# A change to a kernel

A Trainium2 kernel in raw Bass. Each change is traced through the code before it is run; then its result is given, and at the end why.

## The inputs

From the reference program:

~~~python
kernel_name = 'mk_gnn_resnorm_d2_gnn_r8_b1e5bc'
~~~

The reference program's inputs, by name, type and shape:

~~~text
x: float32 [6250, 128]
src: int32 [106250]
dst: int32 [106250]
edge_attr_64: float32 [106250, 64]
edge_weight: float32 [106250]
L0_gnn_w1: float32 [128, 128]
L0_gnn_w2: float32 [128, 128]
L0_gnn_a: float32 [1, 128]
L1_gnn_We1: float32 [64, 128]
L1_gnn_be1: float32 [128]
L1_gnn_We2: float32 [128, 128]
L1_gnn_be2: float32 [128]
L1_gnn_Wt: float32 [1, 128]
L1_gnn_bt: float32 [128]
L1_gnn_Wn1: float32 [256, 128]
L1_gnn_bn1: float32 [128]
L1_gnn_Wn2: float32 [128, 128]
L1_gnn_bn2: float32 [128]
~~~

## The kernel

This version passes the check below. Parts that the changes do not touch are left out, as marked.

~~~python
from contextlib import ExitStack
import concourse.bass as bass
from concourse import mybir
ALU = mybir.AluOpType
ACT = mybir.ActivationFunctionType
F32 = mybir.dt.float32
BF16 = mybir.dt.bfloat16
I32 = mybir.dt.int32
AX = mybir.AxisListType
P = 128
C = 128
NODES = 6250
EDGES = 106250
# ... lines 14 to 17 left out
NB = -(-NODES // P)
NCH = 7
NC = NB // NCH
QE = 512
NQ = -(-EDGES // QE)
# ... lines 23 to 25 left out
GQ, GT = 3, 12
NG = -(-NQ // GQ)
RG = 4
LASTQ = NQ - (NG - 1) * GQ
W = 64
NP = 6400
# ... lines 32 to 36 left out
BIG = float(2 ** 100)
EPS = 1e-5
NT = -(-EDGES // P)
UB = 4
NU = NB // UB
# ... lines 42 to 47 stand in the diff
def need(eng, sem, value):
    if is_int(value) and value <= 0:
        return
    eng.wait_ge(sem, value)
def build(nc, x, src, dst, attr, ew, w1, w2, a, We1, be1, We2, be2, Wt, bt, Wn1, bn1, Wn2, bn2,
          hi_d, y_d, rel_d, scan_d, max_d, sum_d, agg_d, out):
    with ExitStack() as ctx:
        def sb(name, shape, dt=F32):
            return ctx.enter_context(nc.sbuf_tensor(name, shape, dt))
        def sem(name):
            return ctx.enter_context(nc.semaphore(name))
        T = sb("T", [P, 2 * NB, 3, C], BF16)
        acc = sb("acc", [P, 2, NP])
# ... lines 61 to 63 left out
        oh = sb("oh", [P, GT * W])
# ... lines 65 to 79 left out
        baseR = sb("baseR", [1, NQ], I32)
# ... lines 81 to 85 left out
        iotaF = sb("iotaF", [P, W])
# ... lines 87 to 96 left out
        wN2 = sb("wN2", [P, C])
        bn1B = sb("bn1B", [P, C])
        bn2B = sb("bn2B", [P, C])
        st = sb("st", [P, NCH, 6])
        mv = sb("mv", [P, 2, NCH, 2])
        ve = sb("ve", [P, 2, NCH])
        sd = sb("sd", [P, 2, NCH])
        rs = sb("rs", [P, 2, NCH])
        nm = sb("nm", [P, 2, NCH])
        rd = sb("rd", [P, NCH, HEADS])
        TF = T[:, :, :, :].rearrange("p b k c -> p (b k c)").bitcast(F32)
# ... lines 108 to 118 left out
        small = msg[:, 2 * QE + 16:2 * QE + 48]
# ... lines 120 to 126 left out
        unusual = sb("unusual", [1, 1], I32)
# ... lines 128 to 142 left out
        X1 = TF[:, 0:NB * C].rearrange("p (b c) -> p b c", b=NB)
        T2 = TF[:, NB * C:3 * NB * C]
        CW = NCH * C
# ... lines 146 to 148 left out
        xs = chunk_buffers(2)
        yS = chunk_buffers(4)
        x1T = T2[:, 6 * CW:7 * CW]
        T3 = T2[:, 7 * CW:2 * NB * C]
        Yb = T3[:, 0:RB * QE].rearrange("p (r c) -> p r c", r=RB)
        ewB = T3[:, RB * QE:2 * RB * QE].rearrange("p (r c) -> p r c", r=RB)
        atB = T3[:, 2 * RB * QE:2 * RB * QE + RB * 4 * EC].rearrange("p (r c) -> p r c", r=RB)
        atS = msg[0:EC, 0:QE]
        r1S = msg[:, QE:2 * QE]
        twS = G[:, 0, 0:QE]
        efS = G[:, 0, QE:2 * QE]
        zS = G[:, 1, 0:QE]
# ... lines 161 to 166 stand in the diff
        s_w2 = sem("second_weights_loaded")
        s_col = sem("columns_loaded")
        s_x = [sem(f"x_loaded_{c}") for c in range(NC)]
# ... lines 170 to 174 left out
        s_row = sem("base_row_loaded")
# ... lines 176 to 222 left out
        s_m = {n: sem("mid_" + n) for n in ("gT", "dmax", "rd", "gat", "xs", "st", "mv", "ve", "sd", "rs", "nm",
                                            "x1", "xT", "xTc", "y", "ys", "cl")}
        s_mx = [sem(f"mid_x_loaded_{i}") for i in range(2)]
        s_yw = [sem(f"y_written_{i}") for i in range(2)]
        s_gy = [sem(f"y_gathered_{i}") for i in range(RB)]
        s_at = [sem(f"attributes_loaded_{i}") for i in range(RB)]
        s_ew = [sem(f"edge_weights_loaded_{i}") for i in range(RB)]
        s_b = {n: sem("edge_" + n) for n in ("at", "atc", "h1", "r1", "ef", "tw", "efs", "z", "zs", "h", "oh",
# ... lines 231 to 237 stand in the diff
        s_odd_s = sem("oddities_summed")
        s_pre = {"ones": s_oh, "base": s_exs, "dst": s_db[0], "rows": s_db[1], "fill": s_db[2], "tables": s_ds[0]}
        s_1 = {"turn": s_g[0][0], "idx": s_ds[1], "rows": s_g[0][1], "dc": s_g[0][2], "xt": s_g[1][0],
# ... lines 241 to 245 left out
               "back": s_g[3][1], "loaded": s_g[3][2], "t": s_ext}
        s_3 = {"table": s_ew[1], "turn": s_at[1], "idx": s_b["idx"], "rows": s_gy[0], "dc": s_at[2],
               "dt": s_at[3], "same": s_b["oh"], "at": s_at[0], "ew": s_ew[0], "t": s_b["at"],
               "tc": s_b["atc"], "h1": s_b["h1"], "r1": s_b["r1"], "ef": s_b["ef"], "tw": s_b["tw"],
               "efs": s_b["efs"], "z": s_b["z"], "zs": s_b["zs"], "h": s_b["h"], "sum": s_b["agg"],
               "new": s_b["acc"], "stored": s_gy[1], "back": s_ew[2], "loaded": s_ew[3], "bt": s_gy[2]}
        s_passed = {n: sem("waits_passed_" + n) for n in ("sp", "pool", "pe")}
        ctx.enter_context(nc.allow_non_contiguous_dma(reason="a few hundred words in all"))
        block = ctx.enter_context(nc.Block())
        def unit_of(unit, part, blocks):
            flat = T[:, :, :, :].rearrange("p b k c -> p b (k c)")
            if is_int(unit):
                return flat[:, 2 * UB * unit:2 * UB * unit + 2 * blocks:2, part * C:(part + 1) * C]
            return flat[:, bass.ds(2 * UB * unit, blocks, 2), part * C:(part + 1) * C]
        def passed(eng, name):
            eng.sem_inc(s_passed[name], 1)
        def quads(g):
            return LASTQ if is_int(g) and g == NG - 1 else GQ
        def run_steps(eng, step):
# ... lines 265 to 267 left out
            with eng.Fori(0, turns) as k:
# ... lines 269 to 272 left out
        def stage(g, lag):
            if is_int(g):
                return g - lag if 0 <= g - lag < NG else None
            return g - lag
        def later(q, lag):
            if is_int(q):
                return q - lag if 0 <= q - lag < NQ else None
            return q - lag
        def slot(r, k, lag):
            d = r - lag
# ... lines 283 to 294 stand in the diff
            for c in range(NC):
                b1 = min((c + 1) * NCH, FB)
                sp.dma_start(xN[:, c * NCH:b1, :],
                             x[c * NCH * P:b1 * P, :].rearrange("(b p) c -> p b c", p=P)).then_inc(s_x[c], 16)
            sp.wait_ge(s_fill, 6)
            sp.dma_start(xN[0:NODES - FB * P, FB, :], x[FB * P:NODES, :]).then_inc(s_x[NC - 1], 16)
            for u in range(NU + 1):
                b1 = min((u + 1) * UB, NB)
                sp.wait_ge(s_hic, u + 1)
                sp.dma_start(hi_d[u * UB * P:b1 * P, :].rearrange("(b p) c -> p b c", p=P),
                             hiS[:, u * UB:b1, :]).then_inc(s_hw, 16)
# ... lines 306 to 316 left out
            for b0, b1, units in ((0, 4 * UB, 4), (4 * UB, 8 * UB, 8), (8 * UB, NB, NU + 1)):
                sp.wait_ge(s_h3, units)
                sp.dma_start(T[0:W, 2 * b0 + 1:2 * b1:2, :, :], T[W:P, 2 * b0:2 * b1:2, :, :]).then_inc(s_odd, 16)
                first = max(b0 - 1, 0)
                sp.dma_start(T[W:P, 2 * first + 1:2 * b1 - 1:2, :, :],
                             T[0:W, 2 * first + 2:2 * b1:2, :, :]).then_inc(s_odd, 16)
            sp.wait_ge(s_sw, 16 * 6)
            sp.wait_ge(s_flag, 1)
            with sp.If(sp.value_load(unusual[0:1, 0:1], min_val=0, max_val=1) > 0):
# ... lines 326 to 332 left out
                with sp.Fori(0, NB) as b:
                    sp.wait_ge(s_2["back"], b + 1)
                    passed(sp, "sp")
                    sp.dma_start(oldR, sum_d[bass.ds(b * P, P), :]).then_inc(s_2["loaded"], 16)
                sp.wait_ge(s_2["back"], NB + 1)
            with sp.Else():
# ... lines 339 to 352 left out
                sp.wait_ge(s_acc, 2 * NQ)
            def load_x(c):
# ... lines 355 to 357 left out
                b1 = min((c + 1) * NCH, FB)
                if b1 < (c + 1) * NCH:
                    sp.dma_start(xc[c % 2][0:NODES - FB * P, NCH - 1, :], x[FB * P:NODES, :]).then_inc(s_mx[c % 2], 16)
                sp.dma_start(xc[c % 2][:, 0:b1 - c * NCH, :],
                             x[c * CW:b1 * P, :].rearrange("(b p) c -> p b c", p=P)).then_inc(s_mx[c % 2], 16)
            load_x(0)
            load_x(1)
            for c in range(NC):
                load_x(c + 2)
                sp.wait_ge(s_m["ys"], c + 1)
                sp.dma_start(y_d[c * CW:(c + 1) * CW, :].rearrange("(b p) c -> p b c", p=P),
                             yS[c % 2]).then_inc(s_yw[c % 2], 16)
            with sp.If(sp.value_load(unusual[0:1, 0:1], min_val=0, max_val=1) > 0):
                sp.wait_ge(s_m["cl"], 1)
                sp.dma_start(agg_d.rearrange("(p b) c -> p (b c)", p=P), accH[:, 0:NB * C]
                             ).then_inc(s_3["table"], 16)
                def load_tile(t, n):
                    sp.wait_ge(s_3["turn"], t + 1)
                    passed(sp, "sp")
                    sp.dma_start(at0[0:n, :], attr[bass.ds(t * P, n), :]).then_inc(s_3["at"], 16)
                    sp.dma_start(ew0[:, 0:n], ew[bass.ds(t * P, n)].rearrange("(o e) -> o e", o=1)
                                 .to_broadcast([P, n])).then_inc(s_3["ew"], 16)
                with sp.Fori(0, NT - 1) as t:
                    load_tile(t, P)
                load_tile(NT - 1, EDGES - (NT - 1) * P)
                sp.wait_ge(s_3["turn"], NT + 1)
                with sp.Fori(0, NB) as b:
# ... lines 385 to 390 stand in the diff
                    need(sp, s_b["tw"], q - RB + 1)
                    if not last:
                        sp.dma_start(atB[:, r, :].rearrange("p (t c) -> p t c", c=EC),
                                     attr[bass.ds(q * QE, QE), :].rearrange("(t p) c -> p t c", p=P)).then_inc(s_at[r], 16)
                        sp.dma_start(ewB[:, r, :], ew[bass.ds(q * QE, QE)].rearrange("(o e) -> o e", o=1)
                                     .to_broadcast([P, QE])).then_inc(s_ew[r], 16)
                        return
                    full = TAIL // P
                    e0 = q * QE
                    sp.wait_ge(s_b["cl"], 1)
                    sp.dma_start(atB[:, r, 0:full * EC].rearrange("p (t c) -> p t c", c=EC),
                                 attr[e0:e0 + full * P, :].rearrange("(t p) c -> p t c", p=P)).then_inc(s_at[r], 16)
                    sp.dma_start(atB[0:TAIL - full * P, r, full * EC:(full + 1) * EC],
# ... lines 404 to 425 stand in the diff
            pool.memset(down[:, :], 0.0).then_inc(s_c2, 1)
            pool.memset(up[:, :], 0.0).then_inc(s_c2, 1)
# ... lines 428 to 439 left out
            pool.dma_start(baseR[:, :], dst[0:(NQ - 1) * QE + 1:QE].rearrange("(p q) -> p q", p=1)).then_inc(s_row, 16)
# ... lines 441 to 447 left out
            pool.dma_start(wN2[:, :], Wn2).then_inc(s_col, 16)
            pool.dma_start(bn1B[:, :], bn1.rearrange("(o c) -> o c", o=1).to_broadcast([P, C])).then_inc(s_col, 16)
            pool.dma_start(bn2B[:, :], bn2.rearrange("(o c) -> o c", o=1).to_broadcast([P, C])).then_inc(s_col, 16)
            pool.wait_ge(s_flag, 1)
# ... lines 452 to 486 left out
            with pool.Else():
                def step(g, s, n):
# ... lines 489 to 494 left out
                    for t in range(quads(f) * 4):
                        pool.indirect_dma_start(
                            out=G[:, s, t * C:(t + 1) * C], out_offset=None, in_=hi_d[:, :],
                            in_offset=bass.IndirectOffsetOnAxis(ap=idx[:, s, t:t + 1], axis=0)).then_inc(s_g[s][t // 4], 16)
                run_steps(pool, step)
            pool.wait_ge(s_yw[0], 16 * ((NC + 1) // 2))
            pool.wait_ge(s_yw[1], 16 * (NC // 2))
# ... lines 502 to 541 left out
        def _(act):
# ... lines 543 to 558 left out
            def keep_hi(u):
                b0, b1 = u * UB, min((u + 1) * UB, NB)
# ... lines 561 to 571 left out
            def stage_idx(f, s):
                cnt = quads(f) * 4
                act.activation(idx[:, s, 0:cnt], IDX[:, bass.ds(f * GT, cnt)], ACT.Copy).then_inc(s_idx, 1)
# ... lines 575 to 577 left out
            def second_part(unit, r, blocks=UB):
                act.wait_ge(s_hr, unit + 1)
                act.activation(unit_of(unit, 1, blocks), hjr[:, r, 0:blocks, :], ACT.Copy).then_inc(s_h2, 1)
            def first_part(unit, r, blocks=UB):
                act.wait_ge(s_hh, unit + 1)
                act.activation(unit_of(unit, 0, blocks), HJ[r][:, 0:blocks * C].rearrange("p (b c) -> p b c", b=blocks),
                               ACT.Copy).then_inc(s_h1, 1)
# ... lines 585 to 596 left out
            act.wait_ge(s_flag, 1)
            with act.If(act.value_load(unusual[0:1, 0:1], min_val=0, max_val=1) > 0):
# ... lines 599 to 602 left out
                with act.Fori(0, NT) as t:
# ... lines 604 to 606 left out
                    act.activation(xRT, ps[0][:, 0:P], ACT.Copy).then_inc(s_1["xc"], 1)
                    act.wait_ge(s_1["u"], t + 1)
                    act.activation(u3, ps[2][:, 0:P], ACT.Copy, scale=0.3).then_inc(s_1["v"], 1)
                    act.wait_ge(s_1["log"], t + 1)
                    act.activation(LG[:, bass.ds(t * HEADS, HEADS)], ps[3][:, 0:HEADS], ACT.Copy).then_inc(s_1["lc"], 1)
# ... lines 612 to 616 left out
            with act.Else():
                def step(g, s, n):
                    f, b, p = stage(g, 0), stage(g, 1), stage(g, 2)
                    nq = quads(f) if f is not None else 0
                    def scaled(j):
# ... lines 622 to 625 left out
                        act.activation(V[:, j, :], U[j][:, :], ACT.Copy, scale=0.3).then_inc(s_v, 1)
                    scaled(0)
                    if p is not None:
                        act.wait_ge(s_ext, p + 1)
                        need(act, s_agg, GQ * p)
                        act.activation(EXs[:, :, 1:DC],
                                       EXp[:, HALO * HEADS:(HALO + GT) * HEADS].rearrange("p (t h) -> p t h", h=HEADS),
                                       ACT.Copy).then_inc(s_exs, 1)
# ... lines 634 to 642 left out
            def scale_rows(c, S, src_x, dst_x):
                act.wait_ge(S["nm"], c + 1)
                for i in range(NCH):
                    ins = act.activation(dst_x[:, i, :], src_x[:, i, :], ACT.Identity,
                                         bias=nm[:, c % 2, i:i + 1], scale=rs[:, c % 2, i:i + 1])
                ins.then_inc(S["x1"], 1)
            def deviation(c, S):
                act.wait_ge(S["ve"], c + 1)
                act.activation(sd[:, c % 2, :], ve[:, c % 2, :], ACT.Sqrt).then_inc(S["sd"], 1)
            for c in range(NC + 1):
                if c >= 1:
                    act.wait_ge(s_m["xT"], c)
                    need(act, s_m["y"], c - 1)
                    act.activation(x1T[:, 0:512], ps[2][:, :], ACT.Copy).then_inc(s_m["xTc"], 1)
                    act.activation(x1T[:, 512:CW], ps[3][:, 0:CW - 512], ACT.Copy).then_inc(s_m["xTc"], 1)
                if c < NC:
                    deviation(c, s_m)
                    scale_rows(c, s_m, xs[c % 2], X1[:, c * NCH:(c + 1) * NCH, :])
            with act.If(act.value_load(unusual[0:1, 0:1], min_val=0, max_val=1) > 0):
                with act.Fori(0, NT) as t:
                    act.wait_ge(s_3["turn"], t + 1)
                    act.activation(idx[:, 0, 0:1], IDX[:, bass.ds(t, 1)], ACT.Copy)
                    act.activation(idx[:, 0, 1:2], DSTi[:, bass.ds(t, 1)], ACT.Copy).then_inc(s_3["idx"], 1)
                    act.wait_ge(s_3["h1"], t + 1)
                    act.activation(r1T, ps[2][:, 0:P], ACT.Relu, bias=cols[:, 1:2]).then_inc(s_3["r1"], 1)
                    act.wait_ge(s_3["ew"], 16 * (t + 1))
# ... lines 669 to 680 stand in the diff
                        act.wait_ge(s_ew[rr], 16 * (kk + 1))
                        need(act, s_b["efs"], e)
                        act.activation(twS, ewB[:, rr, :], ACT.Sigmoid, bias=cols[:, 4:5],
                                       scale=cols[:, 3:4]).then_inc(s_b["tw"], 1)
                    if z is not None:
                        act.wait_ge(s_b["zs"], z + 1)
                        need(act, s_b["agg"], z)
                        act.activation(hS, zS, ACT.Relu).then_inc(s_b["h"], 1)
                        if not is_int(z) or z + RB < NQ:
                            stage_b(z + RB, (r - 3) % RB)
                    if h is not None:
# ... lines 692 to 702 stand in the diff
            def settled(ins):
                steps[0] += 1
                ins.then_inc(s_own, 1)
                dve.wait_ge(s_own, steps[0])
# ... lines 707 to 731 left out
            last = msg[:, 2 * QE:2 * QE + 2].unsqueeze(2)
# ... lines 733 to 735 left out
            dve.tensor_scalar(last, DR[:, :, QE - 1:QE], float(W - 1), None, ALU.is_gt)
            settled(dve.tensor_tensor(equal, D4[:, :, 0:QE:P], D4[:, :, P - 1:QE:P], ALU.is_equal))
            dve.scalar_tensor_tensor(out=odd[:, 3:5].unsqueeze(2), in0=D4[:, :, QE - 1:QE], scalar=float(NO_NODE),
                                     in1=last, op0=ALU.is_lt, op1=ALU.mult)
            settled(dve.scalar_tensor_tensor(out=odd[:, 5:13].rearrange("p (k t) -> p k t", k=2),
                                             in0=D4[:, :, 0:QE:P], scalar=float(NO_NODE), in1=equal,
                                             op0=ALU.is_lt, op1=ALU.mult))
            dve.tensor_reduce(odd[:, 13:14], odd[:, 0:13], AX.X, ALU.add).then_inc(s_odd_q, 1)
            dve.tensor_scalar(DS, DS, BIG, None, ALU.mult)
            settled(dve.tensor_scalar(B64i[:, :], D4i[:, :, 0], -W, None, ALU.bitwise_and))
            settled(dve.tensor_copy(B64[:, :], B64i[:, :]))
            for k in range(2):
# ... lines 748 to 754 stand in the diff
                dve.wait_ge(s_et, i + 1)
                dve.tensor_copy(to, ps[7][:, 0:4 * QK[k]].rearrange("p (j q) -> p j q", j=4)).then_inc(s_etc, 1)
            dve.wait_ge(s_col, 16 * 11)
            dve.tensor_scalar(Aw, mask[:, :], cols[:, 0:1], None, ALU.mult)
            dve.wait_ge(s_row, 16)
            settled(dve.tensor_scalar(tabR[:, :], baseR[:, :], -W, None, ALU.bitwise_and))
            dve.tensor_scalar(tabR[:, :], tabR[:, :], 3.0 * C / W, None, ALU.mult).then_inc(s_tab, 1)
            def remainder(unit, r, blocks=UB):
                dve.wait_ge(s_h1, unit + 1)
                hj = HJ[r][:, 0:blocks * C].rearrange("p (b c) -> p b c", b=blocks)
                dve.tensor_tensor(hjr[:, r, 0:blocks, :], hj, unit_of(unit, 0, blocks),
                                  ALU.subtract).then_inc(s_hr, 1)
            def third_part(unit, r, blocks=UB):
                dve.wait_ge(s_h2, unit + 1)
                dve.tensor_tensor(unit_of(unit, 2, blocks), hjr[:, r, 0:blocks, :], unit_of(unit, 1, blocks),
                                  ALU.subtract).then_inc(s_h3, 1)
# ... lines 771 to 784 left out
            dve.memset(acc[:, 0, :], 0.0).then_inc(s_zero, 1)
            dve.wait_ge(s_flag, 1)
            with dve.If(dve.value_load(unusual[0:1, 0:1], min_val=0, max_val=1) > 0):
                dve.memset(acc[:, 1, :], 0.0).then_inc(s_zero, 1)
                dve.memset(ones, 1.0).then_inc(s_pre["ones"], 1)
                dve.tensor_copy(baseF, baseR[:, :]).then_inc(s_pre["base"], 1)
# ... lines 791 to 799 left out
                def spread_destination(t, S):
                    dve.wait_ge(S["turn"], t + 1)
                    dve.tensor_copy(Dc, DSTf[:, bass.ds(t, 1)].to_broadcast([P, P])).then_inc(S["dc"], 1)
                    dve.wait_ge(S["dc"], t + 1)
                    dve.wait_ge(S["dt"], t + 1)
                with dve.Fori(0, NT) as t:
                    spread_destination(t, s_1)
                    dve.tensor_scalar(apart, ps[1][:, 0:P], Dc[:, 0:1], -BIG, ALU.not_equal,
                                      ALU.mult).then_inc(s_1["apart"], 1)
# ... lines 809 to 815 left out
                    for k in range(2):
                        ins = dve.tensor_tensor(LM[:, 4 * k:4 * k + 4, :],
# ... lines 818 to 821 left out
                    dve.tensor_reduce(mTile, LM, AX.X, ALU.max).then_inc(s_1["tm"], 1)
# ... lines 823 to 825 left out
                with dve.Fori(0, NT) as t:
# ... lines 827 to 829 left out
                    dve.tensor_tensor(less, LG[:, bass.ds(t * HEADS, HEADS)], mOld, ALU.subtract).then_inc(s_2["less"], 1)
                    dve.wait_ge(s_2["ex"], t + 1)
                    dve.tensor_tensor(R[:, 0:C].rearrange("p (h c) -> p h c", h=HEADS),
                                      hiT.rearrange("p (h c) -> p h c", h=HEADS),
                                      R[:, C + 1:C + DC].unsqueeze(2).to_broadcast([P, HEADS, HC]),
                                      ALU.mult).then_inc(s_2["r"], 1)
                    dve.wait_ge(s_2["sum"], t + 1)
                    dve.tensor_tensor(newR, ps[0][:, 0:C + DC], oldR, ALU.add).then_inc(s_2["new"], 1)
                dve.wait_ge(s_2["turn"], NT + 1)
                dve.sem_inc(s_2["back"], 1)
                with dve.Fori(0, NB) as b:
                    dve.wait_ge(s_2["t"], b + 1)
                    dve.tensor_copy(accH[:, bass.ds(b * P, P)], ps[0][:, 0:P])
                    dve.tensor_copy(accD[:, bass.ds(b * P, P)], ps[1][0:DC, 0:P]).then_inc(s_2["back"], 1)
                dve.wait_ge(s_2["back"], NB + 1)
            with dve.Else():
# ... lines 846 to 853 left out
                def step(g, s, n):
# ... lines 855 to 863 left out
                    def add(j):
# ... lines 865 to 909 left out
                    if b is not None:
                        dve.wait_ge(s_sh2, b + 1)
                        dve.tensor_tensor_scan(R4[0:BR, ::-1], link[:, bs, P:0:-1], R2[0:BR, ::-1], shp[0:BR, 1:2],
                                               ALU.add, ALU.max).then_inc(s_r4, 1)
                        dve.wait_ge(s_r4, b + 1)
                        need(dve, s_exp, b)
                        dve.tensor_tensor(XM[0:BR, :], logit, R4[0:BR, :], ALU.subtract).then_inc(s_xm, 1)
# ... lines 917 to 925 left out
                dve.wait_ge(s_acc, 2 * NQ)
            def moments(c, S):
                dve.wait_ge(S["xs"], c + 1)
                for i in range(NCH):
                    ins = dve.bn_stats(st[:, i, :], xs[c % 2][:, i, :])
                ins.then_inc(S["st"], 1)
                dve.wait_ge(S["st"], c + 1)
                need(dve, S["x1"], c - 1)
                for i in range(NCH):
                    ins = dve.bn_aggr(mv[:, c % 2, i, :], st[:, i, :])
                ins.then_inc(S["mv"], 1)
                dve.wait_ge(S["mv"], c + 1)
                dve.tensor_scalar(ve[:, c % 2, :], mv[:, c % 2, :, 1], EPS, None, ALU.add).then_inc(S["ve"], 1)
            def factors(c, S):
                dve.wait_ge(S["sd"], c + 1)
                dve.reciprocal(rs[:, c % 2, :], sd[:, c % 2, :]).then_inc(S["rs"], 1)
                dve.wait_ge(S["rs"], c + 1)
                dve.scalar_tensor_tensor(out=nm[:, c % 2, :], in0=mv[:, c % 2, :, 0], scalar=-1.0,
                                         in1=rs[:, c % 2, :], op0=ALU.mult, op1=ALU.mult).then_inc(S["nm"], 1)
            BANKS = ((0, 4), (4, NCH - 4))
            for c in range(NC + 2):
                if c < NC:
# ... lines 948 to 957 left out
                    for k, (b0, n) in enumerate(BANKS):
                        ins = dve.tensor_tensor(
# ... lines 960 to 965 left out
                    dve.wait_ge(s_mx[c % 2], 16 * (c // 2 + 1) + 16 * (c == NC - 1))
                    dve.tensor_tensor(xs[c % 2], xs[c % 2], xc[c % 2], ALU.add).then_inc(s_m["xs"], 1)
                    moments(c, s_m)
                if c >= 2:
                    dve.wait_ge(s_m["y"], c - 1)
                    need(dve, s_yw[c % 2], 16 * ((c - 2) // 2))
                    for k, (b0, n) in enumerate(BANKS):
                        ins = dve.tensor_tensor(yS[c % 2][:, b0:b0 + n, :],
# ... lines 974 to 978 left out
            def add_shares(b):
                dve.tensor_scalar(share, bn2B[:, :], count[:, bass.ds(b, 1)], None,
                                  ALU.mult).then_inc(s_share, 1)
                dve.wait_ge(s_share, b + 1)
                row = X1[:, bass.ds(b, 1), :].rearrange("p b c -> p (b c)")
                dve.scalar_tensor_tensor(out=row, in0=row, scalar=2.0, in1=share, op0=ALU.mult,
                                         op1=ALU.add).then_inc(s_x2, 1)
            dve.memset(accH, 0.0).then_inc(s_m["cl"], 1)
            dve.wait_ge(s_m["cl"], 1)
            with dve.If(dve.value_load(unusual[0:1, 0:1], min_val=0, max_val=1) > 0):
                with dve.Fori(0, NT) as t:
# ... lines 990 to 995 left out
                    dve.scalar_tensor_tensor(out=efT, in0=ps[3][:, 0:P], scalar=cols[:, 2:3], in1=twT,
                                             op0=ALU.add, op1=ALU.mult).then_inc(s_3["efs"], 1)
                    dve.wait_ge(s_3["z"], t + 1)
                    dve.wait_ge(s_3["rows"], 32 * (t + 1))
                    dve.tensor_tensor(zR, ps[4][:, 0:C], hiT, ALU.add).then_inc(s_3["zs"], 1)
                    dve.wait_ge(s_3["sum"], t + 1)
                    dve.tensor_tensor(newR[:, 0:C], ps[5][:, 0:C], oldR[:, 0:C], ALU.add).then_inc(s_3["new"], 1)
                with dve.Fori(0, NB) as b:
                    add_shares(b)
                    dve.wait_ge(s_x2, b + 1)
                dve.wait_ge(s_3["turn"], NT + 1)
                dve.sem_inc(s_3["back"], 1)
# ... lines 1008 to 1015 stand in the diff
                        dve.wait_ge(s_b["agg"], g4 + 1)
                        need(dve, s_b["acc"], g4)
                        base = dve.value_load(baseR[0:1, bass.ds(g4, 1)], min_val=0, max_val=NODES - 1)
                        w_ = accH[:, bass.ds(base, W)]
                        dve.tensor_tensor(w_, ps[4][:, 0:W], w_, ALU.add).then_inc(s_b["acc"], 1)
                    if z is not None:
                        rr, kk = slot(r, k, 3)
                        dve.wait_ge(s_gy[rr], 64 * (kk + 1))
                        dve.wait_ge(s_b["z"], z + 1)
                        need(dve, s_b["h"], z)
                        dve.tensor_tensor(zS, ps[3][:, :], Yb[:, rr, :], ALU.add).then_inc(s_b["zs"], 1)
                        need(dve, s_b["agg"], z)
                        dve.tensor_tensor(ohB.rearrange("p (t n) -> p t n", n=W),
                                          iotaF[:, :].unsqueeze(1).to_broadcast([P, 4, W]),
                                          R64[:, bass.ds(z * 4, 4)].unsqueeze(2).to_broadcast([P, 4, W]),
                                          ALU.is_equal).then_inc(s_b["oh"], 1)
                    if e is not None:
                        dve.wait_ge(s_b["ef"], e + 1)
                        dve.wait_ge(s_b["tw"], e + 1)
                        need(dve, s_b["z"], e)
                        dve.scalar_tensor_tensor(out=efS, in0=ps[2][:, :], scalar=cols[:, 2:3], in1=twS,
                                                 op0=ALU.add, op1=ALU.mult).then_inc(s_b["efs"], 1)
                    if t is not None:
                        dve.wait_ge(s_b["at"], t + 1)
                        need(dve, s_b["h1"], t)
# ... lines 1041 to 1064 stand in the diff
            def project(unit, banks, turns, half, copied, done):
                need(pe, copied, unit - turns + 1)
                for b in range(unit * UB, min((unit + 1) * UB, NB)):
# ... lines 1068 to 1077 left out
            for c in range(NC + 1):
                if c < NC:
                    pe.wait_ge(s_x[c], 16 * (1 + (c == NC - 1)))
# ... lines 1081 to 1090 left out
                if c == NC - 2:
                    pe.wait_ge(s_odd_q, 1)
                    pe.matmul(ps[7][0:1, 0:1], odd[:, 13:14], iotaF[:, 1:2], start=True, stop=True).then_inc(s_odd_s, 1)
                if c == NC - 1:
                    pe.wait_ge(s_sc, 1)
                    pe.wait_ge(s_flag, 1)
# ... lines 1097 to 1101 left out
            pe.wait_ge(s_flag, 1)
# ... lines 1103 to 1105 left out
            with pe.If(pe.value_load(unusual[0:1, 0:1], min_val=0, max_val=1) > 0):
                pe.wait_ge(s_pre["ones"], 1)
                pe.wait_ge(s_pre["base"], 1)
                pe.matmul(ps[0][:, 0:NQ], ones, baseF, start=True, stop=True).then_inc(s_pre["dst"], 1)
# ... lines 1110 to 1145 left out
            with pe.Else():
                def step(g, s, n):
# ... lines 1148 to 1178 left out
                    def logit(of, at, j, i):
                        t = 4 * j + i
                        tile = E[:, j, i * P:(i + 1) * P]
                        first = is_int(of) and of == 0
# ... lines 1183 to 1238 left out
                pe.wait_ge(s_acc, 2 * NQ)
            def bank(first, i):
                return ps[first + i // 4][:, (i % 4) * P:(i % 4 + 1) * P]
            for c in range(NC + 2):
                if c < NC:
                    need(pe, s_m["gat"], c)
                    for i in range(NCH):
                        n0 = (c * NCH + i) * P
# ... lines 1247 to 1255 left out
                if 1 <= c <= NC:
                    pe.wait_ge(s_m["x1"], c)
# ... lines 1258 to 1261 left out
            with pe.If(pe.value_load(unusual[0:1, 0:1], min_val=0, max_val=1) > 0):
                with pe.Fori(0, NT) as t:
# ... lines 1264 to 1271 left out
                    passed(pe, "pe")
                    pe.matmul(ps[3][:, 0:P], wE2[:, :], r1T, start=True, stop=True).then_inc(s_3["ef"], 1)
                    pe.wait_ge(s_3["efs"], t + 1)
                    passed(pe, "pe")
# ... lines 1276 to 1278 left out
                    passed(pe, "pe")
                    pe.matmul(ps[5][:, 0:C], same, hR, start=True, stop=True).then_inc(s_3["sum"], 1)
                with pe.Fori(0, NB) as b:
                    pe.wait_ge(s_3["loaded"], 16 * (b + 1))
# ... lines 1283 to 1290 stand in the diff
                        pe.wait_ge(s_b["oh"], g4 + 1)
                        need(pe, s_b["acc"], g4)
                        for i in range(4):
                            ins = pe.matmul(ps[4][:, 0:W], hS[:, i * C:(i + 1) * C], ohB[:, i * W:(i + 1) * W],
                                            start=(i == 0), stop=(i == 3))
                        ins.then_inc(s_b["agg"], 1)
                    if z is not None:
                        pe.wait_ge(s_b["efs"], z + 1)
                        need(pe, s_b["zs"], z)
                        for i in range(4):
                            ins = pe.matmul(ps[3][:, i * C:(i + 1) * C], efS[:, i * P:(i + 1) * P], wN1[:, 1, :],
                                            start=True, stop=True)
                        ins.then_inc(s_b["z"], 1)
                    if e is not None:
                        pe.wait_ge(s_b["r1"], e + 1)
                        need(pe, s_b["efs"], e)
                        pe.matmul(ps[2][:, :], wE2[:, :], r1S, start=True, stop=True).then_inc(s_b["ef"], 1)
                    if h is not None:
                        pe.wait_ge(s_b["atc"], h + 1)
                        need(pe, s_b["r1"], h)
                        pe.matmul(ps[1][:, :], wE1[:, :], atS, start=True, stop=True).then_inc(s_b["h1"], 1)
                    if t is not None:
                        last = is_int(t) and t == NQ - 1
                        pe.wait_ge(s_at[r], 16 * (k + 1) + 16 * last)
                        need(pe, s_b["atc"], t)
                        passed(pe, "pe")
                        for i in range(4):
# ... lines 1318 to 1330 stand in the diff
        "L1_gnn_Wn2", "L1_gnn_bn2"]
def kernel(**inputs):
    import numpy as np
# ... lines 1334 to 1352 left out
~~~

## The check

Each version is built for the chip and then run in the instruction-level simulator with its race detector on. The run must end, and the outputs must be finite and agree with the reference within bounds. A version can fail by a data race, a semaphore race, a deadlock, NaN or inf, wrong values, a read of memory that it has not written, or a refusal by the build. The simulator fills memory that was never written with NaN and refuses most reads of bytes that still belong to an earlier tile.

## Change 1, to the kernel above

~~~diff
--- before.py
+++ after.py
@@ -42,6 +42,9 @@
 HR = 3
 RB = 4
 assert NQ // RB - 3 == NB and NU * UB + 1 == NB and NU % HR == 0 and NU % 4 == 0
+LAG = 7
+NEWTON = 11
+LOOPED = NQ // RB + 1 - LAG
 assert NCH * NC == NB and NQ % RB == 0 and 16 <= QF < QK[1] <= P
 def is_int(v):
     return isinstance(v, int)
@@ -161,6 +164,8 @@
         hS = G[:, 1, QE:2 * QE]
         ohB = G[:, 2, 0:4 * W]
         accH = acc[:, 0, :]
+        xF, aF, yF = xs[0][:, 0, :], xs[0][:, 1, :], yS[0][:, 0, :]
+        rest = NB - LOOPED
         accD = acc[0:DC, 1, :]
         ps = [ctx.enter_context(nc.psum_tensor(f"ps{i}", [P, 512], F32)) for i in range(8)]
         s_w = sem("weights_loaded")
@@ -231,7 +236,7 @@
                                              "agg", "acc", "idx", "cl")}
         s_share = sem("shares_ready")
         s_x2 = sem("shares_added")
-        s_f = {n: sem("last_" + n) for n in ("o", "xs", "st", "mv", "ve", "sd", "rs", "nm", "x1")}
+        s_f = {n: sem("last_" + n) for n in ("copy", "nr", "o", "xs", "st", "mv", "ve", "sd", "rs", "nm", "x1")}
         s_out = [sem(f"output_written_{i}") for i in range(2)]
         s_flag = sem("edges_judged")
         s_odd_q = sem("oddities_found")
@@ -283,12 +288,15 @@
             return d % RB, k + d // RB
         def run_edges(eng, edge):
             for q in range(2 * RB):
-                edge(q, q % RB, q // RB)
-            with eng.Fori(2, NQ // RB - 1) as k:
+                edge(q, q % RB, q // RB, None)
+            with eng.Fori(2, LAG) as k:
                 for r in range(RB):
-                    edge(k * RB + r, r, k)
+                    edge(k * RB + r, r, k, None)
+            with eng.Fori(LAG, NQ // RB - 1) as k:
+                for r in range(RB):
+                    edge(k * RB + r, r, k, k - LAG)
             for q in range(NQ - RB, NQ + 4):
-                edge(q, q % RB, q // RB)
+                edge(q, q % RB, q // RB, q // RB - LAG)
         @block.sync
         def _(sp):
             FB = NB - 1
@@ -385,6 +393,15 @@
                     sp.wait_ge(s_3["back"], b + 1)
                     passed(sp, "sp")
                     sp.dma_start(oldR[:, 0:C], agg_d[bass.ds(b * P, P), :]).then_inc(s_3["loaded"], 16)
+                for c in range(NC):
+                    sp.wait_ge(s_f["x1"], c + 1)
+                    b1 = min((c + 1) * NCH, FB)
+                    sp.dma_start(out[c * CW:b1 * P, :].rearrange("(b p) c -> p b c", p=P),
+                                 yS[c % 2][:, 0:b1 - c * NCH, :]).then_inc(s_out[c % 2], 16)
+                last = yS[(NC - 1) % 2]
+                sp.dma_start(out[FB * P:NODES, :], last[0:NODES - FB * P, NCH - 1, :]).then_inc(s_out[(NC - 1) % 2], 16)
+                sp.wait_ge(s_out[0], 16 * ((NC + 1) // 2 + NC % 2))
+                sp.wait_ge(s_out[1], 16 * (NC // 2 + 1 - NC % 2))
             with sp.Else():
                 def load(q, r, last=False):
                     need(sp, s_b["at"], q - RB + 1)
@@ -404,22 +421,29 @@
                                  attr[e0 + full * P:EDGES, :]).then_inc(s_at[r], 16)
                     sp.dma_start(ewB[:, r, 0:TAIL], ew[e0:EDGES].rearrange("(o e) -> o e", o=1)
                                  .to_broadcast([P, TAIL])).then_inc(s_ew[r], 16)
+                def store(m):
+                    sp.wait_ge(s_f["x1"], m + 1)
+                    sp.dma_start(out[bass.ds(m * P, P), :], yF).then_inc(s_out[0], 16)
                 for q in range(RB):
                     load(q, q)
-                with sp.Fori(0, NQ // RB - 2) as k:
+                with sp.Fori(0, LAG + 1) as k:
                     for r in range(RB):
                         load(k * RB + RB + r, r)
+                with sp.Fori(LAG + 1, NQ // RB - 2) as k:
+                    for r in range(RB):
+                        load(k * RB + RB + r, r)
+                    store(k - LAG - 1)
                 for q in range(NQ - RB, NQ):
                     load(q, q % RB, q == NQ - 1)
-            for c in range(NC):
-                sp.wait_ge(s_f["x1"], c + 1)
-                b1 = min((c + 1) * NCH, FB)
-                sp.dma_start(out[c * CW:b1 * P, :].rearrange("(b p) c -> p b c", p=P),
-                             yS[c % 2][:, 0:b1 - c * NCH, :]).then_inc(s_out[c % 2], 16)
-            last = yS[(NC - 1) % 2]
-            sp.dma_start(out[FB * P:NODES, :], last[0:NODES - FB * P, NCH - 1, :]).then_inc(s_out[(NC - 1) % 2], 16)
-            sp.wait_ge(s_out[0], 16 * ((NC + 1) // 2 + NC % 2))
-            sp.wait_ge(s_out[1], 16 * (NC // 2 + 1 - NC % 2))
+                for m in range(NQ // RB - 3 - LAG, LOOPED):
+                    store(m)
+                sp.wait_ge(s_f["x1"], LOOPED + 1)
+                b0 = LOOPED * P
+                sp.dma_start(out[b0:FB * P, :].rearrange("(b p) c -> p b c", p=P), yS[1][:, 0:rest - 1, :]
+                             ).then_inc(s_out[1], 16)
+                sp.dma_start(out[FB * P:NODES, :], yS[1][0:NODES - FB * P, rest - 1, :]).then_inc(s_out[1], 16)
+                sp.wait_ge(s_out[0], 16 * LOOPED)
+                sp.wait_ge(s_out[1], 32)
         @block.gpsimd
         def _(pool):
             pool.memset(ident[:, :], 0.0).then_inc(s_c2, 1)
@@ -669,12 +693,16 @@
                     act.activation(twT, ew0, ACT.Sigmoid, bias=cols[:, 4:5], scale=cols[:, 3:4]).then_inc(s_3["tw"], 1)
                     act.wait_ge(s_3["zs"], t + 1)
                     act.activation(hR, zR, ACT.Relu).then_inc(s_3["h"], 1)
+                for c in range(NC):
+                    deviation(c, s_f)
+                    need(act, s_out[c % 2], 16 * (c // 2))
+                    scale_rows(c, s_f, xs[c % 2], yS[c % 2])
             with act.Else():
                 def stage_b(q, r):
                     act.activation(idx[:, r, 0:4], IDX[:, bass.ds(q * 4, 4)], ACT.Copy).then_inc(s_b["idx"], 1)
                 for q in range(RB):
                     stage_b(q, q)
-                def edge(q, r, k):
+                def edge(q, r, k, m):
                     z, e, h = later(q, 3), later(q, 2), later(q, 1)
                     if e is not None:
                         rr, kk = slot(r, k, 2)
@@ -692,11 +720,11 @@
                         act.wait_ge(s_b["h1"], h + 1)
                         need(act, s_b["ef"], h)
                         act.activation(r1S, ps[1][:, :], ACT.Relu, bias=cols[:, 1:2]).then_inc(s_b["r1"], 1)
+                    if r == 1 and m is not None and (not is_int(m) or m < LOOPED):
+                        act.wait_ge(s_b["acc"], (m + LAG - 1) * RB)
+                        need(act, s_f["o"], m)
+                        act.activation(aF, accH[:, bass.ds(m * P, P)], ACT.Copy).then_inc(s_f["copy"], 1)
                 run_edges(act, edge)
-            for c in range(NC):
-                deviation(c, s_f)
-                need(act, s_out[c % 2], 16 * (c // 2))
-                scale_rows(c, s_f, xs[c % 2], yS[c % 2])
         @block.vector
         def _(dve):
             steps = [0]
@@ -748,7 +776,15 @@
                 ins = dve.tensor_scalar(D128[:, k, :], D4[:, k, :], B64[:, k:k + 1], None, ALU.subtract)
             ins.then_inc(s_p, 1)
             dve.wait_ge(s_odd_s, 1)
-            dve.tensor_scalar(unusual[:, :], ps[7][0:1, 0:1], 1.0, None, ALU.min).then_inc(s_flag, 1)
+            dve.wait_ge(s_row, 16)
+            late = small[0:1, 24:26]
+            first = oh[0:1, 2 * P:2 * P + LOOPED]
+            ahead = oh[0:1, 3 * P:3 * P + LOOPED]
+            settled(dve.tensor_scalar(first, iotaF[0:1, 0:LOOPED], float(P), float(P), ALU.mult, ALU.add))
+            settled(dve.tensor_tensor(ahead, first, baseR[0:1, (LAG - 1) * RB:(LAG - 1 + LOOPED) * RB:RB], ALU.is_gt))
+            settled(dve.tensor_reduce(late[:, 0:1], ahead, AX.X, ALU.add))
+            settled(dve.tensor_tensor(late[:, 1:2], late[:, 0:1], ps[7][0:1, 0:1], ALU.add))
+            dve.tensor_scalar(unusual[:, :], late[:, 1:2], 1.0, None, ALU.min).then_inc(s_flag, 1)
             for i in range(4):
                 lst, k = i // 2, i % 2
                 to = (IDX, R64)[lst][:, k * P * 4:(k * P + QK[k]) * 4].rearrange("p (q j) -> p j q", j=4)
@@ -1008,8 +1044,54 @@
                 with dve.Fori(0, NB) as b:
                     dve.wait_ge(s_3["bt"], b + 1)
                     dve.tensor_copy(accH[:, bass.ds(b * P, P)], ps[0][:, 0:P]).then_inc(s_3["back"], 1)
+                for c in range(NC):
+                    dve.wait_ge(s_f["o"], c + 1)
+                    need(dve, s_f["x1"], c - 1)
+                    for k, (b0, n) in enumerate(BANKS):
+                        ins = dve.tensor_tensor(
+                            xs[c % 2][:, b0:b0 + n, :].rearrange("p b c -> p (b c)"),
+                            X1[:, c * NCH + b0:c * NCH + b0 + n, :].rearrange("p b c -> p (b c)"),
+                            ps[2 * (c % 2) + k][:, 0:n * C], ALU.add)
+                    ins.then_inc(s_f["xs"], 1)
+                    moments(c, s_f)
+                    factors(c, s_f)
             with dve.Else():
-                def edge(q, r, k):
+                def finish(m, n, o, x1, xf, yf):
+                    dve.wait_ge(s_f["o"], m + 1)
+                    dve.tensor_tensor(xf, x1, o, ALU.add).then_inc(s_f["xs"], 1)
+                    dve.wait_ge(s_f["xs"], m + 1)
+                    for i in range(n):
+                        ins = dve.bn_stats(st[:, i, :], xf[:, i * C:(i + 1) * C])
+                    ins.then_inc(s_f["st"], 1)
+                def scale(m, n):
+                    dve.wait_ge(s_f["st"], m + 1)
+                    for i in range(n):
+                        ins = dve.bn_aggr(mv[:, 0, i, :], st[:, i, :])
+                    ins.then_inc(s_f["mv"], 1)
+                    dve.wait_ge(s_f["mv"], m + 1)
+                    v, y, t = ve[:, 0, 0:n], rs[:, 0, 0:n], sd[:, 0, 0:n]
+                    left = [0]
+                    def seen(ins):
+                        left[0] += 1
+                        ins.then_inc(s_f["nr"], 1)
+                        dve.wait_ge(s_f["nr"], NEWTON * m + left[0])
+                    seen(dve.tensor_scalar(v, mv[:, 0, 0:n, 1], EPS, None, ALU.add))
+                    seen(dve.tensor_scalar(t.bitcast(I32), v.bitcast(I32), 1, None, ALU.arith_shift_right))
+                    seen(dve.tensor_scalar(y.bitcast(I32), t.bitcast(I32), -1.0, float(0x5f3759df), ALU.mult, ALU.add))
+                    for i in range(3):
+                        seen(dve.tensor_tensor(t, y, y, ALU.mult))
+                        seen(dve.scalar_tensor_tensor(out=t, in0=t, scalar=-0.5, in1=v, op0=ALU.mult, op1=ALU.mult))
+                        ins = dve.scalar_tensor_tensor(out=y, in0=t, scalar=1.5, in1=y, op0=ALU.add, op1=ALU.mult)
+                        if i < 2:
+                            seen(ins)
+                    ins.then_inc(s_f["rs"], 1)
+                def normalise(m, n, xf, yf):
+                    dve.wait_ge(s_f["rs"], m + 1)
+                    for i in range(n):
+                        ins = dve.tensor_scalar(yf[:, i * C:(i + 1) * C], xf[:, i * C:(i + 1) * C], mv[:, 0, i, 0:1],
+                                                rs[:, 0, i:i + 1], ALU.subtract, ALU.mult)
+                    ins.then_inc(s_f["x1"], 1)
+                def edge(q, r, k, m):
                     g4, z, e = later(q, 4), later(q, 3), later(q, 2)
                     t = later(q, 0)
                     if g4 is not None:
@@ -1041,24 +1123,24 @@
                         dve.tensor_copy(atS, ps[0][0:EC, :]).then_inc(s_b["atc"], 1)
                     if not is_int(q) and r == 0:
                         add_shares(k - 2)
+                    if m is not None and (not is_int(m) or m < LOOPED):
+                        if r == 2:
+                            dve.wait_ge(s_x2, m + 1)
+                            finish(m, 1, ps[5][:, 0:C], X1[:, bass.ds(m, 1), :].rearrange("p b c -> p (b c)"), xF, yF)
+                        if r == 3:
+                            scale(m, 1)
+                            need(dve, s_out[0], 16 * m)
+                            normalise(m, 1, xF, yF)
                     if is_int(q) and q == NQ - 2:
                         dve.wait_ge(s_b["tw"], NQ - RB)
                         dve.memset(atB[:, RB - 1, :], 0.0)
                         dve.memset(ewB[:, RB - 1, :], 0.0).then_inc(s_b["cl"], 1)
                 run_edges(dve, edge)
-            dve.wait_ge(s_x2, NB)
-            for c in range(NC + 1):
-                if c < NC:
-                    dve.wait_ge(s_f["o"], c + 1)
-                    need(dve, s_f["x1"], c - 1)
-                    for k, (b0, n) in enumerate(BANKS):
-                        ins = dve.tensor_tensor(
-                            xs[c % 2][:, b0:b0 + n, :].rearrange("p b c -> p (b c)"),
-                            X1[:, c * NCH + b0:c * NCH + b0 + n, :].rearrange("p b c -> p (b c)"),
-                            ps[2 * (c % 2) + k][:, 0:n * C], ALU.add)
-                    ins.then_inc(s_f["xs"], 1)
-                    moments(c, s_f)
-                    factors(c, s_f)
+                xr, yr = (v[:, 0:rest, :].rearrange("p b c -> p (b c)") for v in (xs[1], yS[1]))
+                dve.wait_ge(s_x2, NB)
+                finish(LOOPED, rest, ps[6][:, 0:rest * C], X1[:, LOOPED:NB, :].rearrange("p b c -> p (b c)"), xr, yr)
+                scale(LOOPED, rest)
+                normalise(LOOPED, rest, xr, yr)
         @block.tensor
         def _(pe):
             pe.wait_ge(s_c, 4)
@@ -1283,8 +1365,14 @@
                     passed(pe, "pe")
                     pe.transpose(ps[0][:, 0:P], oldR[:, 0:C], ident[:, :]).then_inc(s_3["bt"], 1)
                 pe.wait_ge(s_3["back"], NB + 1)
+                for c in range(NC):
+                    need(pe, s_f["xs"], c - 1)
+                    for i in range(NCH):
+                        n0 = (c * NCH + i) * P
+                        ins = pe.matmul(bank(2 * (c % 2), i), accH[:, n0:n0 + P], wN2[:, :], start=True, stop=True)
+                    ins.then_inc(s_f["o"], 1)
             with pe.Else():
-                def edge(q, r, k):
+                def edge(q, r, k, m):
                     g4, z, e, h, t = (later(q, lag) for lag in (4, 3, 2, 1, 0))
                     if g4 is not None:
                         pe.wait_ge(s_b["h"], g4 + 1)
@@ -1318,13 +1406,15 @@
                             ins = pe.transpose(ps[0][0:EC, i * P:(i + 1) * P], atB[:, r, i * EC:(i + 1) * EC],
                                                ident[:, :])
                         ins.then_inc(s_b["at"], 1)
+                    if r == 1 and m is not None and (not is_int(m) or m < LOOPED):
+                        pe.wait_ge(s_f["copy"], m + 1)
+                        need(pe, s_f["xs"], m)
+                        pe.matmul(ps[5][:, 0:C], aF, wN2[:, :], start=True, stop=True).then_inc(s_f["o"], 1)
                 run_edges(pe, edge)
                 pe.wait_ge(s_b["acc"], NQ)
-            for c in range(NC):
-                need(pe, s_f["xs"], c - 1)
-                for i in range(NCH):
-                    n0 = (c * NCH + i) * P
-                    ins = pe.matmul(bank(2 * (c % 2), i), accH[:, n0:n0 + P], wN2[:, :], start=True, stop=True)
+                for i in range(rest):
+                    n0 = (LOOPED + i) * P
+                    ins = pe.matmul(ps[6][:, i * C:(i + 1) * C], accH[:, n0:n0 + P], wN2[:, :], start=True, stop=True)
                 ins.then_inc(s_f["o"], 1)
 _INS = ["x", "src", "dst", "edge_attr_64", "edge_weight", "L0_gnn_w1", "L0_gnn_w2", "L0_gnn_a", "L1_gnn_We1",
         "L1_gnn_be1", "L1_gnn_We2", "L1_gnn_be2", "L1_gnn_Wt", "L1_gnn_bt", "L1_gnn_Wn1", "L1_gnn_bn1",
~~~

### Trace

1. Hunks in order.
- Constants: `LAG = 7`, `NEWTON = 11`, `LOOPED`. NB = 49, NQ = 208, NQ//RB = 52, so LOOPED = 46.
- Views: `xF`, `aF` are blocks 0 and 1 of `xs[0]`, `yF` is block 0 of `yS[0]`, `rest` = 3.
- `s_f` gains "copy" and "nr".
- `run_edges`: two loops, k = 2..6 with m None, k = 7..50 with m = 0..43; the tail gives m = 44 (q 204..207) and 45 (q 208..211).
- SP: old stores move into the If; the Else gains `store(m)` from `yF` on `s_out[0]` and two `yS[1]` stores on `s_out[1]`.
- ACT: the old tail moves into the If; the Else copies `accH` into `aF`.
- DVE: the new flag uses `small`, `oh`, `iotaF`, `baseR`, `ps[7]`. The old tail moves into the If; `finish`, `scale`, `normalise` use `ps[5]`, `ps[6]`, `st`, `mv`, `ve`, `rs`, `sd`.
- PE: the old tail moves into the If; new matmuls write `ps[5]` and `ps[6]`.

2. Which branch runs? The test is `128(m+1) > baseR[24+4m]`. The slice 24:208:4 has 46 entries, and `iotaF[0:1, 0:46]` lies within W = 64. With destinations sorted and evenly spread (17 edges a node), `baseR[q]` is about 30.1q, or 723 + 120.5m. At m = 0: 128 against 723. At m = 45: 5888 against about 6144. No entry fires, so the Else runs on such inputs; their generator is left out.

3. Flag instructions. Each goes through `settled`, and `baseR` is read after `dve.wait_ge(s_row, 16)`. The last add has one PSUM input, on partition 0 like its SBUF input. All addresses are static, since `late`, `first` and `ahead` use Python integers. Other users of `small[24:26]` and `oh[256:430]`, and the writer of `iotaF`, are left out.

4. Does ACT's copy race with DVE on `accH`? The copy of block m waits `s_b["acc"] >= (m+6)*4`, so quads 0..4m+23 are added. Later adds write `accH[:, bass.ds(base, W)]` from `baseR[4m+24]` upward, which the flag puts at or above 128(m+1): the bytes are disjoint. At m = 0 ACT stands in edge 29 and needs acc 24, given by DVE in edge 27 (g4 = 23). At m = 45 it needs 204, given in edge 207.

5. `aF` and `ps[5]`. ACT overwrites `aF` after `s_f["o"] >= m`, the end of the previous matmul. PE reads it after "copy" >= m+1 and writes `ps[5]` after "xs" >= m, DVE's previous read. DVE reads after "o" >= m+1. The printed Else edges use only `ps[0..4]`. The stationary operand `aF` is static, which is what a copy out of a register-addressed `accH` supplies.

6. Can these waits cycle? In edge 29, PE waits on the copy, which ACT issues after its `h1 >= 29` wait, met earlier in PE's edge 29. DVE edge 30 waits "o" 1 from PE edge 29. PE edge 33 needs "xs" 1 from DVE edge 30. Every wait points to an earlier point, so no cycle forms.

7. `s_x2`. `add_shares(k - 2)` runs at r == 0 for k = 2..50, blocks 0..48, across both loops. `finish(m)` at k = m+7 waits m+1 while the count is m+6. In the tail it waits 45, 46 and 49 against 49.

8. `xF`, `st`, `mv` on DVE. `finish(m)` writes `xF`, last read by `normalise(m-1)`, with no wait on "x1" by DVE. These are same-engine write-after-read cases. Here the `yF` store chain and waits lie between. Every read-after-write has a wait: "xs", "st", "mv", "nr", "rs". In `normalise`, `mv` was written before the "mv" wait and `rs` before the "rs" wait.

9. `nr` count. Three `seen` calls, then 3 + 3 + 2 in the loop, give 11 = NEWTON. At m = 0 the waits are 1..11, at m = 20 221..231, at m = 46 507..517. Each wait follows its own increment on one engine.

10. Newton values. `t = bits(v) >> 1`, then `y = -t + 0x5f3759df` into an int32 view. The ALU computes in fp32, so the seed loses its bits below about 2^7 of 2^23 mantissa steps, a relative 1e-5. Each step gives t = -0.5·y²·v and y = (t + 1.5)·y. From 3.4% error, three steps reach about 1e-6 or better. `(x - mean) * rs` equals the old `x*rs + nm`. The shift has int32 on both sides; whether the builder takes the immediate `1` for it is not shown, though `bitwise_and` with `-W` has the same form.

11. `yF` and `s_out[0]`. `normalise(m)` waits `16*m`, all earlier stores. `store(m)` waits "x1" >= m+1, so one store is in flight at a time. SP covers m = 0..41 (k = 8..49), then `range(42, 46)`: 46 stores, matching `16 * LOOPED`. Loads run q = 0..3, 4..35, 36..203, then 204..207.

12. SP order. `store(0)` follows loads 36..39; load 39 needs at >= 36 (PE edge 35) and tw >= 36 (ACT edge 37). ACT edge 37 needs PE edge 36's `h1` and earlier DVE edges up to 36. DVE edge 35 holds `need(dve, s_out[0], 16 * m)` with m = 1, which is `store(0)`.

13. That needs tracing exactly. Load 39 waits `tw >= 39-4+1 = 36`, the increment for e = 35, issued in ACT edge 37. Before it stands `need(act, s_b["efs"], 35)`, the increment for e = 34, issued in DVE edge 36. DVE reaches edge 36 only after edge 35 (k = 8, r = 3, m = 1), where it waits `s_out[0] >= 16`. The only increment of `s_out[0]` to 16 is `store(0)`, issued by SP at the end of trip k = 8, after `load(8*4+4+3 = 39, 3)`. The chain closes: SP waits on ACT edge 37, ACT on DVE edge 36, DVE on SP's store. Check of indices: `Fori(LAG + 1, ...)` starts at k = 8, loads 36..39, and `store(k - LAG - 1)` = store(0). For engines, m = k - LAG gives m = 1 at k = 8, q = 32..35. The cycle is real and depends on no timing.

14. Remaining places. The final block waits: PE `acc >= 208` before `ps[6]` (384 columns, one bank), DVE "o" >= 47, SP "x1" >= 47 with two stores giving 32. Rows 5888..6143 and 106 tail rows complete the output. In the If branch the removed `dve.wait_ge(s_x2, NB)` is covered by the per-block wait in the `add_shares` loop. Removed blocks take their "o", "x1", "sd", "nm", `s_out` waits into the If unchanged.

15. Weighing. The cycle of step 13 is certain on every schedule of the Else branch, at DVE edge 35. Accesses before it are ordered by the printed lines in steps 3 to 11. A refusal of the shift or a clash in the unseen scratch users would come earlier but is not shown. The run is forecast to stop in a deadlock.

Verdict before the run: it deadlocks (chance of passing: 6 in 100).

### Result

The version deadlocked.

~~~text
DeadlockException: Deadlock detected!
simulate(): machine quiescent with 5 timeline(s) still parked — deadlock:
  Core 0: ACT waits for DVE, DVE waits for SP, SP waits for ACT.
  The program has branches, so an instruction said to be still to come may never run.
  Core 0: ACT is stuck at I-2344 (RegisterAlu, just before kernel.py:716): edge_zs (Sem221) is 33 and must be >= 34. DVE I-5291 (TensorTensor, kernel.py:1108) adds 1 on each pass of its loop, and DVE is stuck in that loop at I-5517; 10 more instructions would add to it.
  Core 0: DVE is stuck at I-5517 (EventSemaphore, just before kernel.py:1091): output_written_0 (Sem241) is 0 and must be >= 16. SP I-521 (DMACopy, kernel.py:426) would add 16, but comes 6 instructions after I-9388, where SP is stuck; 4 more instructions would add to it.
  Core 0: SP is stuck at I-9388 (FusedRegOps, just before kernel.py:410): edge_tw (Sem218) is 35 and must be >= 36. ACT I-2341 (Activation, kernel.py:711) adds 1 on each pass of its loop, and ACT is stuck in that loop at I-2344; 9 more instructions would add to it.
  Core 0: PE is stuck at I-9087 (EventSemaphore, just before kernel.py:1382): edge_h (Sem222) is 33 and must be >= 34. ACT I-2346 (Activation, kernel.py:716) adds 1 on each pass of its loop, and ACT is stuck in that loop at I-2344; 10 more instructions would add to it.
  Core 0: PL is stuck at I-1339 (RegisterAlu, just before kernel.py:550): edge_idx (Sem226) is 37 and must be >= 38. ACT I-2355 (Activation, kernel.py:702) adds 1 on each pass of its loop, and ACT is stuck in that loop at I-2344; 6 more instructions would add to it.
~~~

## Trying a fix

Step 13 found this: SP's edge_tw at 35 of 36 is load 39, ACT's edge_zs at 33 of 34 holds its edge 36, and DVE's output_written_0 at 0 of 16 awaits store(0). The same order puts store(42) behind load 207; both stores must precede their loads.

~~~diff
--- before.py
+++ after.py
@@ -431,10 +431,11 @@
                         load(k * RB + RB + r, r)
                 with sp.Fori(LAG + 1, NQ // RB - 2) as k:
+                    store(k - LAG - 1)
                     for r in range(RB):
                         load(k * RB + RB + r, r)
-                    store(k - LAG - 1)
+                store(NQ // RB - 3 - LAG)
                 for q in range(NQ - RB, NQ):
                     load(q, q % RB, q == NQ - 1)
-                for m in range(NQ // RB - 3 - LAG, LOOPED):
+                for m in range(NQ // RB - 2 - LAG, LOOPED):
                     store(m)
                 sp.wait_ge(s_f["x1"], LOOPED + 1)
~~~

In trip k, the store waits for DVE edge 4k-1, whose loads were issued a trip earlier, and precedes load 4k+7. Stores 0..41, then 42, then 43..45 still total 46. Before load 207, store(42) frees DVE edge 203, so edge 206 can raise "cl". Stores 43 and 44 free edges 207 and 211. The remaining risk is a fault the deadlock hid, in the tail, the final yS[1] stores or the Newton values. Chance of passing: 86 in 100.

The patched version passed the check.

The pass confirms that the reordered stores cure the deadlock on the simulator; the patched version was not run on a chip. No edge-load overlap is given up: load 4k+4 already needs DVE edge 4k+1, past the store's edge 4k-1. The forecast's "issued a trip earlier" is false: load 4k-1 belongs to trip k-2. The tail got the same mending at `store(42)`, which no run tested alone. DVE's `s_gy` waits depend on Pool gathers whose lines are left out, so that these close no further cycle rests on the passing run, not on the printed code.

## Why change 1 failed

The rule comes from the code: an increment behind a wait in one engine's stream must not be needed to meet that wait. The `tw` and `zs` waits also stand in the kernel before the change, where DVE never waited on an output store inside the edge loop. The cycle depends on no timing, so a chip taking the `Else` branch would hang too (not run).

The trace in hindsight. Step 13 decided it, with the right SP and DVE waits. Its ACT link, `efs` 35 in edge 37, is a true dependency, but ACT stops earlier, at its `zs` wait in edge 36.

Step 8 is false in "the `yF` store chain ... lie between": the wait for `store(m-1)` comes at r == 3, after `finish(m)` at r == 2.

Step 2 guessed sorted destinations and step 3 rested on left-out lines. Step 3 also overstates "Each goes through `settled`": the last flag instruction, which writes `unusual`, increments `s_flag` instead.

The deadlock settled that the `Else` branch ran and that the build took the shift of step 10. It left the Newton values untested; the pass of the patched version shows outputs within the check's bounds on its inputs.

To carry over. When a change makes a compute engine wait inside a pipelined loop on a DMA issued by a queue that also prefetches, number the trip and list the waits that stand before that DMA in the issuing stream. None may need an increment that comes after the compute engine's wait, in the loop or in the tail.
